# A change to a kernel

A Trainium2 kernel in raw Bass. Each change is traced through the code before it is run; then its result is given, and at the end why.

## The inputs

The reference program's inputs, by name, type and shape:

~~~text
x: float32 [1, 512, 512]
ctx_1024: float32 [1, 8192, 512]
L0_xattn_Wq: float32 [512, 512]
L0_xattn_bq: float32 [512]
L0_xattn_Wk: float32 [512, 512]
L0_xattn_bk: float32 [512]
L0_xattn_Wv: float32 [512, 512]
L0_xattn_bv: float32 [512]
L0_xattn_Wo: float32 [512, 512]
L0_xattn_bo: float32 [512]
L0_attn_w_qkv: float32 [512, 1536]
L0_attn_proj_matrix: float32 [16, 32, 128]
L0_attn_w_out: float32 [512, 512]
L0_attn_b_out: float32 [512]
L0_ffn_W1: float32 [2048, 512]
L0_ffn_b1: float32 [2048]
L0_ffn_W2: float32 [512, 2048]
L0_ffn_b2: float32 [512]
~~~

## The kernel

This version passes the check below. Parts that the changes do not touch are left out, as marked.

~~~python
from contextlib import ExitStack
import concourse.bass as bass
from concourse import mybir
F32 = mybir.dt.float32
F16 = mybir.dt.float16
BF16 = mybir.dt.bfloat16
ALU = mybir.AluOpType
ACT = mybir.ActivationFunctionType
AXX = mybir.AxisListType.X
RMAX = bass.bass_isa.ReduceOp.max
P = 128
E = 512
S = 512
KEYS = 8192
H = 16
D = E // H
HG = P // D
G = H // HG
KC = E // P
QT = S // P
CH = 1024
NCH = KEYS // CH
KB = CH // P
HALF = CH // 512
STEPS = NCH * G
PAIR = 2 * G
ROWS = 3 * D
SHIFT_UNIT = 64.0
SCALE = float(D) ** -0.5
FEAT = 128
FF = 2048
FT = FF // P
MAGIC = 1.5 * 2.0 ** 23
EPS = 1e-5
MX = [("MX", j, qt, kk) for j in range(HG) for qt in range(QT) for kk in range(HALF)]
PLAN = [MX[0:5], MX[5:10], MX[10:15], MX[15:20], MX[20:24], MX[24:28], MX[28:32], [("MB",)]]
SIDE = [("DN", 0), ("KP", 0), ("KP", 1), ("VP", 0), ("VP", 1)]
MX_END = 6
POOL_BLOCKS = 6
RING_P = 4
PER_STEP = sum(len(x) for x in PLAN)
FIRST = ([("KP0", m, h) for m in range(2) for h in range(HALF)]
         + [("XT", kc) for kc in range(KC)]
         + [("QP", g) for g in range(G)]
         + [("VP0", b) for b in range(KB)]
         + MX + [("MB",)])
BASE = len(FIRST)
def step_items(n):
    return PLAN if n + 1 < STEPS else [[] for row in PLAN]
def side_items(n):
    keep = {"DN": True, "KP": n + 2 < STEPS, "VP": n // G + 1 < NCH}
    return [x for x in SIDE if keep[x[0]]]
def first_item(n):
    return BASE + sum(len(r) for m in range(n) for r in step_items(m))
def cross_attention(nc, sb, ps, sem, ctx, t):
    Wk = sb("Wk", [P, KC, E], F32)
    Wv = sb("Wv", [P, KC, E], F32)
    bq = sb("bq", [P, G], F32)
    bk = sb("bk", [P, G], F32)
    ctxT = [sb(f"ctxT{i}", [P, KC, CH], F32) for i in range(2)]
    V = [sb(f"V{i}", [P, KB, E], F32) for i in range(2)]
    Wq = V[1][:, 0:KC, :]
    x = V[1][:, KC:KC + QT, :]
    Kpack = [sb(f"Kpack{g}", [P, HG, CH], F16) for g in range(G)]
    Qpack = sb("Qpack", [P, H, S], F16)
    kf = sb("kf", [P, CH], F32)
    KH = sb("KH", [P, CH], F16)
    KL = sb("KL", [P, CH], F16)
    probs = sb("probs", [P, RING_P, HG, S], F32)
    psum = sb("probs_sum", [P, HG, S], F32)
    ones = sb("ones", [P, D], F32)
    maxp = sb("maxp", [P, HG * QT, HALF], F32)
    cmax = sb("cmax", [P, HG * QT], F32)
    rmax = sb("rmax", [P, G, HG * QT], F32)
    mrep = sb("mrep", [P, QT, HG, D], F32)
    mq = [sb(f"mq{i}", [P, G, S], F16) for i in range(2)]
    drop = [sb(f"drop{i}", [P, S], F32) for i in range(2)]
    alpha = drop
    stats = sb("stats", [P, QT, 6], F32)
    mv = sb("mv", [P, QT, 2], F32)
    std = sb("std", [P, QT], F32)
    rstd = sb("rstd", [P, QT], F32)
    eps = t["eps"]
    ident, acc, den = t["ident"], t["acc"], t["den"]
    xn = probs[:, 0, :, :]
    xnT = probs[:, 1, :, :]
    qf = drop[1][:, :]
    packing = mrep[:, :, :, :].rearrange("p q j r -> p (q j r)").bitcast(F16)
    QH, QL = packing[:, 0:S], packing[:, S:2 * S]
    scores = [ps(f"scores{i}", [P, 2, S], F32) for i in range(2)]
    numer = ps("numer", [P, S], F32)
    side = ps("side", [P, S], F32)
    ring = [ps(f"ring{i}", [P, 512], F32) for i in range(2)]
    loaded = {k: sem(f"loaded_{k}") for k in ("x", "wk", "wq", "wv", "b")}
    ctx_loaded = [sem(f"ctx_loaded{i}") for i in range(2)]
    pool_setup = sem("pool_setup")
    ring_full = [sem(f"ring_full{i}") for i in range(2)]
    ring_free = [sem(f"ring_free{i}") for i in range(2)]
    side_full = sem("side_full")
    side_free = sem("side_free")
# ... lines 101 to 105 left out
    k_split = sem("k_split")
# ... lines 107 to 113 left out
    drop_ready = sem("drop_ready")
    alpha_ready = sem("alpha_ready")
    row_loaded = [sem(f"row_loaded{i}") for i in range(2)]
    scaled = sem("scaled")
    merged = sem("merged")
    pool_added = sem("pool_added")
    def slot(k):
        return k % 2
    def use(k, i, more=0):
        return k // 2 + more + (PER_STEP * PAIR // 2) * i
    def side_use(s, item, i, more=0):
        return (sum(len(side_items(n)) for n in range(s)) + side_items(s).index(item) + more
                + len(SIDE) * PAIR * i)
    def item_index(s, *item):
        if s is None:
            return FIRST.index(item)
        return first_item(s) + [it for row in step_items(s) for it in row].index(item)
    last_side = sum(len(side_items(n)) for n in range(STEPS)) + 1
    def loop(eng, body):
        turns = (NCH - 2) // 2
        with eng.Fori(0, turns) as i:
            for s in range(PAIR):
                body(s, i)
        for s in range(PAIR * turns, STEPS):
            body(s, 0)
    block = ctx.enter_context(nc.Block())
    @block.sync
    def _(sp):
        ctx_view = t["ctxT"].rearrange("(k p) n -> p k n", p=P)
        def pack_k(g):
            for j in range(HG):
                rows = slice(D * j, D * (j + 1))
                sp.dma_start(Kpack[g][0:D, j, :], KH[rows, :]).then_inc(k_packed[g], 16)
                sp.dma_start(Kpack[g][D:2 * D, j, :], KL[rows, :]).then_inc(k_packed[g], 16)
                sp.dma_start(Kpack[g][2 * D:3 * D, j, :], KH[rows, :]).then_inc(k_packed[g], 16)
        def shift_row(m_g, m_p, m_par):
            sp.dma_start(Qpack[ROWS:ROWS + 1, m_g * HG:(m_g + 1) * HG, :],
                         mq[m_p][0:P:D, m_g, :]).then_inc(row_loaded[m_par], 16)
        sp.dma_start(ctxT[0][:, :, :], ctx_view[:, :, 0:CH]).then_inc(ctx_loaded[0], 16)
        sp.dma_start(ctxT[1][:, :, :], ctx_view[:, :, CH:2 * CH]).then_inc(ctx_loaded[1], 16)
        for m in range(2):
            sp.wait_ge(k_split, m + 1)
            pack_k(m)
        for g in range(G):
            sp.wait_ge(q_split, g + 1)
            for j in range(HG):
                h, rows = g * HG + j, slice(D * j, D * (j + 1))
                sp.dma_start(Qpack[0:D, h, :], QH[rows, :]).then_inc(q_packed, 16)
                sp.dma_start(Qpack[D:2 * D, h, :], QH[rows, :]).then_inc(q_packed, 16)
                sp.dma_start(Qpack[2 * D:3 * D, h, :], QL[rows, :]).then_inc(q_packed, 16)
        k = item_index(None, "MB")
        sp.wait_ge(ring_free[slot(k)], use(k, 0, 2))
        shift_row(0, 0, 0)
        def step(s, i):
            g, c = s % G, s // G
            if s + 2 < STEPS:
                sp.wait_ge(k_split, s + 3 + PAIR * i)
                pack_k((s + 2) % G)
            if g == 2 and c + 2 < NCH:
                dst = ctxT[c % 2]
                cols = bass.ds(CH * (c + 2) + 2 * CH * i, CH)
                sp.dma_start(dst[:, :, :], ctx_view[:, :, cols]).then_inc(ctx_loaded[c % 2], 16)
            if s + 1 < STEPS:
                m = s + 1
                k = item_index(s, "MB")
                sp.wait_ge(ring_free[slot(k)], use(k, i, 2))
                shift_row(m % G, (m // G) % 2, m % 2)
        loop(sp, step)
    @block.gpsimd
    def _(pool):
        for name, w in (("wk", Wk), ("wq", Wq), ("wv", Wv)):
            pool.dma_start(w[:, :, :], t[name].rearrange("(k p) n -> p k n", p=P)).then_inc(loaded[name], 16)
        pool.memset(ident[:, :], 0.0).then_inc(pool_setup, 1)
        pool.wait_ge(pool_setup, 1)
        pool.affine_select(out=ident[:, :], in_=ident[:, :], compare_op=ALU.not_equal, fill=1.0,
                           base=0, pattern=[[-1, P]], channel_multiplier=1).then_inc(pool_setup, 1)
        def split_k():
            pool.tensor_tensor(KL[:, :], kf[:, :], KH[:, :], ALU.subtract).then_inc(k_split, 1)
        pool.sem_inc(pool_added, POOL_BLOCKS - 1)
        for half in range(HALF):
            k = item_index(None, "KP0", 0, half)
            pool.wait_ge(ring_free[slot(k)], use(k, 0, 2))
        split_k()
        for half in range(HALF):
            k = item_index(None, "KP0", 1, half)
            pool.wait_ge(ring_free[slot(k)], use(k, 0, 2))
        split_k()
        def step(s, i):
            g, c = s % G, s // G
            pool.wait_ge(alpha_ready, s + 1 + PAIR * i)
            pool.wait_ge(merged, s + 1 + PAIR * i)
            pool.tensor_tensor(acc[:, g, :], acc[:, g, :], alpha[s % 2][:, :], ALU.mult).then_inc(scaled, 1)
            pool.wait_ge(side_free, side_use(s, ("DN", 0), i, 2))
            pool.tensor_tensor(den[:, g, :], den[:, g, :], alpha[s % 2][:, :], ALU.mult).then_inc(scaled, 1)
            for b in range(1, POOL_BLOCKS):
                if b == 1:
                    pool.wait_ge(side_full, side_use(s, ("DN", 0), i, 1))
                for half in range(2):
                    pool.wait_ge(probs_ready[half], KB * s + b + 2 + KB * PAIR * i)
                first = probs[:, 0, :, :] if b == 1 else psum[:, :, :]
                if b > 1:
                    pool.wait_ge(pool_added, (POOL_BLOCKS - 1) * (s + 1) + b - 1 + (POOL_BLOCKS - 1) * PAIR * i)
                pool.tensor_tensor(psum[:, :, :], first, probs[:, b % RING_P, :, :], ALU.add).then_inc(pool_added, 1)
                if b == 3 and s + 2 < STEPS:
                    pool.wait_ge(side_free, side_use(s, ("KP", HALF - 1), i, 2))
                    split_k()
        loop(pool, step)
    @block.scalar
    def _(act):
        act.dma_start(x[:, :, :], t["x_in"].rearrange("(q p) n -> p q n", p=P)).then_inc(loaded["x"], 16)
        act.dma_start(bq[:, :], t["bq"]).then_inc(loaded["b"], 16)
        act.dma_start(bk[:, :], t["bk"]).then_inc(loaded["b"], 16)
        act.sem_inc(probs_ready[0], 1)
        act.sem_inc(probs_ready[1], 1)
        def free(instr, k):
            return instr.then_inc(ring_free[slot(k)], 1)
        def k_out(g, half, src):
            cols = slice(512 * half, 512 * (half + 1))
            act.activation(kf[:, cols], src[:, :], ACT.Identity, bias=bk[:, g:g + 1])
            return act.activation(KH[:, cols], src[:, :], ACT.Identity, bias=bk[:, g:g + 1])
        act.wait_ge(loaded["b"], 32)
        k = 0
        for it in FIRST:
            if it[0] == "KP0":
                _, m, half = it
                if m > 0:
                    act.wait_ge(k_packed[m - 1], 16 * 3 * HG)
                act.wait_ge(ring_full[slot(k)], use(k, 0, 1))
                free(k_out(m, half, ring[slot(k)]), k)
                if (m, half) == (1, HALF - 1):
                    act.wait_ge(norm, 2)
                    act.activation(std[:, :], mv[:, :, 1], ACT.Sqrt, bias=eps[:, 0:1]).then_inc(std_ready, 1)
            elif it[0] == "QP":
                g = it[1]
                if g > 0:
                    act.wait_ge(q_split, g)
                act.wait_ge(ring_full[slot(k)], use(k, 0, 1))
                free(act.activation(qf, ring[slot(k)][:, :], ACT.Identity, bias=bq[:, g:g + 1]), k)
            elif it[0] == "VP0":
                act.wait_ge(ring_full[slot(k)], use(k, 0, 1))
                free(act.activation(V[0][:, it[1], :], ring[slot(k)][:, :], ACT.Copy), k)
            k += 1
        act.wait_ge(drop_ready, 1)
        act.activation(alpha[0][:, :], drop[0][:, :], ACT.Exp, scale=SHIFT_UNIT * SCALE).then_inc(alpha_ready, 1)
        def step(s, i):
            g, c = s % G, s // G
            for b in range(KB):
                for half in range(2):
                    act.wait_ge(scores_ready[half], KB * s + b + 1 + KB * PAIR * i)
                    if half == 0:
                        act.wait_ge(probs_used, KB * s + b + 1 + KB * PAIR * i)
                        before = (b - RING_P) % KB
                        if before < POOL_BLOCKS:
                            of_this = max(before, 1) if b >= RING_P else 0
                            act.wait_ge(pool_added, (POOL_BLOCKS - 1) * (s + 1 + PAIR * i) + of_this)
                        else:
                            act.wait_ge(side_full, side_use(s, ("DN", 0), i, 1))
                    act.activation(probs[:, b % RING_P, 2 * half:2 * half + 2, :], scores[half][:, :, :], ACT.Exp,
                                   scale=SCALE).then_inc(probs_ready[half], 1)
                it = SIDE[(b + 1) // 2] if b % 2 else None
                if it in side_items(s):
                    act.wait_ge(side_full, side_use(s, it, i, 1))
                    if it[0] == "KP":
                        if it[1] == 0:
                            m = s + 1
                            act.wait_ge(k_packed[m % G], 16 * 3 * HG * (m // G + 1) + 2 * 16 * 3 * HG * i)
                        k_out((s + 2) % G, it[1], side).then_inc(side_free, 1)
                    else:
                        act.activation(V[(c + 1) % 2][:, 2 * g + it[1], :], side[:, :], ACT.Copy).then_inc(side_free, 1)
            if s + 1 < STEPS:
                act.wait_ge(drop_ready, s + 2 + PAIR * i)
                act.wait_ge(scaled, 2 * (s + 1) + 2 * PAIR * i)
                act.activation(alpha[(s + 1) % 2][:, :], drop[(s + 1) % 2][:, :], ACT.Exp,
                               scale=SHIFT_UNIT * SCALE).then_inc(alpha_ready, 1)
        loop(act, step)
    @block.vector
    def _(dve):
        dve.memset(ones[:, :], 1.0)
        for g in range(G):
            dve.memset(Kpack[g][ROWS:ROWS + 1, :, :], SHIFT_UNIT)
        dve.memset(eps[:, :], EPS).then_inc(norm, 1)
        dve.memset(acc[:, :, :], 0.0)
        dve.memset(den[:, :, :], 0.0)
        dve.memset(psum[:, :, :], 0.0)
        for b in range(POOL_BLOCKS, KB):
            dve.memset(probs[:, b % RING_P, :, :], 0.0)
        dve.memset(rmax[:, :, :], -3.0e38)
        dve.memset(mq[1][:, :, :], 60000.0).then_inc(merged, 1)
        dve.wait_ge(loaded["x"], 16)
        for q in range(QT):
            dve.bn_stats(stats[:, q, :], x[:, q, :]).then_inc(max_chain, 1)
# ... lines 305 to 312 left out
            ins = dve.tensor_scalar(xn[:, q, :], x[:, q, :], mv[:, q, 0:1], rstd[:, q:q + 1],
                                    ALU.subtract, ALU.mult)
        ins.then_inc(xn_ready, 1)
        chain = [QT + 1]
        def free(instr, k):
            return instr.then_inc(ring_free[slot(k)], 1)
        def max_part(it, k, i):
            _, j, qt, kk = it
            dve.wait_ge(ring_full[slot(k)], use(k, i, 1))
            free(dve.reduce_max(maxp[:, j * QT + qt, kk:kk + 1], ring[slot(k)][:, :], axis=AXX), k)
        def running_max(g, k_last, i, turn):
            dve.wait_ge(ring_free[slot(k_last)], use(k_last, i, 2))
            dve.wait_ge(ring_free[slot(k_last - 1)], use(k_last - 1, i, 2))
            dve.reduce_max(cmax[:, :], maxp[:, :, :], axis=AXX).then_inc(max_parts, 1)
            dve.wait_ge(max_parts, 2 * turn + 1 + 2 * PAIR * i)
            dve.tensor_tensor(rmax[:, g, :], rmax[:, g, :], cmax[:, :], ALU.max).then_inc(max_parts, 1)
            dve.wait_ge(max_parts, 2 * turn + 2 + 2 * PAIR * i)
            spread = rmax[:, g, :].rearrange("p (j q) -> p q j", j=HG).unsqueeze(3).broadcast_to([P, QT, HG, D])
            dve.tensor_copy(mrep[:, :, :, :], spread).then_inc(mrep_ready, 1)
        def shift(m_g, m_p, m_par, k, i, turn):
            dve.wait_ge(ring_full[slot(k)], use(k, i, 1))
            free(dve.tensor_scalar(mq[m_p][:, m_g, :], ring[slot(k)][:, :], -1.0 / SHIFT_UNIT, None, ALU.mult), k)
            dve.wait_ge(ring_free[slot(k)], use(k, i, 2))
            if turn is not None:
                dve.wait_ge(alpha_ready, turn + PAIR * i)
            dve.tensor_tensor(drop[m_par][:, :], mq[m_p][:, m_g, :], mq[1 - m_p][:, m_g, :],
                              ALU.subtract).then_inc(drop_ready, 1)
        for k, it in enumerate(FIRST):
            if it[0] == "XT":
                dve.wait_ge(ring_full[slot(k)], use(k, 0, 1))
                free(dve.tensor_copy(xnT[:, it[1], :], ring[slot(k)][:, :]), k)
            elif it[0] == "QP":
# ... lines 345 to 354 left out
            elif it[0] == "MB":
                dve.wait_ge(q_packed, 16 * 3 * H)
                running_max(0, k_last, 0, 0)
                shift(0, 0, 0, k, 0, None)
        def denominators(s, i):
            dve.wait_ge(side_full, side_use(s, ("DN", 0), i, 1) if s < STEPS else last_side)
            gb = (s - 1) % G
            dve.tensor_tensor(den[:, gb, :], den[:, gb, :], side[:, :], ALU.add).then_inc(side_free, 1)
        def step(s, i):
            g, c = s % G, s // G
            m = s + 1
            k = first_item(s)
            k_last = None
            for b, row in enumerate(step_items(s)):
                for n, it in enumerate(row):
                    if it[0] == "MX":
                        max_part(it, k, i)
                        k_last = k
                        if (b, n) == (0, 2):
                            denominators(s, i)
                    elif it[0] == "MB":
                        shift(m % G, (m // G) % 2, m % 2, k, i, s + 1)
                    k += 1
                if b == 0 and not row:
                    denominators(s, i)
                if b == MX_END and k_last is not None:
                    running_max(m % G, k_last, i, m)
            dve.wait_ge(probs_used, KB * (s + 1) + RING_P + KB * PAIR * i)
            dve.wait_ge(scaled, 2 * (s + 1) + 2 * PAIR * i)
            dve.tensor_tensor(acc[:, g, :], acc[:, g, :], numer[:, :], ALU.add).then_inc(merged, 1)
        loop(dve, step)
        denominators(STEPS, 0)
    @block.tensor
    def _(pe):
# ... lines 389 to 392 left out
        def claim(k, i):
            pe.wait_ge(ring_free[slot(k)], use(k, i, 1))
            return ring[slot(k)]
        def full(instr, k):
            instr.then_inc(ring_full[slot(k)], 1)
        def k_product(g, src, half, k, i):
            out = claim(k, i)
            for kc in range(KC):
                ins = pe.matmul(out[:, :], Wk[:, kc, g * P:(g + 1) * P], src[:, kc, 512 * half:512 * (half + 1)],
                                start=kc == 0, stop=kc == KC - 1)
            full(ins, k)
        def v_product(src, kb, k, i):
            out = claim(k, i)
            for kc in range(KC):
                ins = pe.matmul(out[:, :], src[:, kc, kb * P:(kb + 1) * P], Wv[:, kc, :],
                                start=kc == 0, stop=kc == KC - 1)
            full(ins, k)
        def max_product(g, it, k, i):
            _, j, qt, kk = it
            out = claim(k, i)
            full(pe.matmul(out[:, :], Qpack[0:ROWS, g * HG + j, qt * P:(qt + 1) * P],
                           Kpack[g][0:ROWS, j, 512 * kk:512 * (kk + 1)], start=True, stop=True), k)
        def max_rows(k, i, turn):
            pe.wait_ge(mrep_ready, turn + PAIR * i)
            out = claim(k, i)
            for qt in range(QT):
                ins = pe.matmul(out[:, qt * P:(qt + 1) * P], mrep[:, qt, :, :].rearrange("p j r -> p (j r)"),
                                ident[:, :], start=True, stop=True)
            full(ins, k)
        pe.wait_ge(loaded["wk"], 16)
        pe.wait_ge(ctx_loaded[0], 16)
        for k, it in enumerate(FIRST):
            if it[0] == "KP0":
                k_product(it[1], ctxT[0], it[2], k, 0)
            elif it[0] == "XT":
                if it[1] == 0:
                    pe.wait_ge(xn_ready, 1)
# ... lines 430 to 443 left out
                full(ins, k)
            elif it[0] == "VP0":
                if it[1] == 0:
                    pe.wait_ge(loaded["wv"], 16)
                v_product(ctxT[0], it[1], k, 0)
            elif it[0] == "MX":
                if it[1:] == (0, 0, 0):
                    pe.wait_ge(q_packed, 16 * 3 * H)
# ... lines 452 to 455 left out
        def denominators(s, i):
            pe.wait_ge(side_free, side_use(s, ("DN", 0), i, 1) if s < STEPS else last_side)
            for b in range(POOL_BLOCKS, KB + 1):
                if b == KB:
                    pe.wait_ge(pool_added, (POOL_BLOCKS - 1) * (s + 1 + PAIR * i))
                tile = psum if b == KB else probs[:, b % RING_P, :, :]
                for j in range(HG):
                    ins = pe.matmul(side[D * j:D * (j + 1), :], ones[:, :], tile[:, j, :],
                                    start=b == POOL_BLOCKS, stop=b == KB)
            ins.then_inc(side_full, 1)
        def weigh(s, b, i):
            c, g = s // G, s % G
            for half in range(2):
                pe.wait_ge(probs_ready[half], KB * s + b + 2 + KB * PAIR * i)
            if b == 0:
                pe.wait_ge(merged, s + 1 + PAIR * i)
            for j in range(HG):
                h = g * HG + j
                ins = pe.matmul(numer[D * j:D * (j + 1), :], V[c % 2][:, b, h * D:(h + 1) * D],
                                probs[:, b % RING_P, j, :], start=b == 0, stop=b == KB - 1)
            ins.then_inc(probs_used, 1)
        def step(s, i):
            c, g = s // G, s % G
            m, m2 = s + 1, s + 2
            pe.wait_ge(row_loaded[s % 2], 16 * (s // 2 + 1) + 16 * (PAIR // 2) * i)
            def item(it, k):
                if it[0] == "MX":
                    if it[1:] == (0, 0, 0):
                        pe.wait_ge(k_packed[m % G], 16 * 3 * HG * (m // G + 1) + 2 * 16 * 3 * HG * i)
                    max_product(m % G, it, k, i)
                else:
                    max_rows(k, i, s + 2)
            def side_product(it, kc):
                if kc == 0:
                    pe.wait_ge(side_free, side_use(s, it, i, 1))
                if it[0] == "KP":
                    cc, kg, half = m2 // G, m2 % G, it[1]
                    if kc == 0 and half == 0:
                        pe.wait_ge(ctx_loaded[cc % 2], 16 * (cc // 2 + 1) + 16 * i)
                    ins = pe.matmul(side[:, :], Wk[:, kc, kg * P:(kg + 1) * P],
                                    ctxT[cc % 2][:, kc, 512 * half:512 * (half + 1)], start=kc == 0, stop=kc == KC - 1)
                else:
                    cc, kb = c + 1, 2 * g + it[1]
                    if kc == 0 and it[1] == 0:
                        pe.wait_ge(ctx_loaded[cc % 2], 16 * (cc // 2 + 1) + 16 * i)
                    ins = pe.matmul(side[:, :], ctxT[cc % 2][:, kc, kb * P:(kb + 1) * P], Wv[:, kc, :],
                                    start=kc == 0, stop=kc == KC - 1)
                if kc == KC - 1:
                    ins.then_inc(side_full, 1)
            k = first_item(s)
            for b, row in enumerate(step_items(s)):
                todo = list(zip(row, range(k, k + len(row))))
                k += len(row)
                for half in range(2):
                    pe.wait_ge(probs_ready[half], KB * s + b + 1 + KB * PAIR * i)
                    for jj in range(2):
                        j = 2 * half + jj
                        ins = pe.matmul(scores[half][:, jj, :], Kpack[g][0:ROWS + 1, j, b * P:(b + 1) * P],
                                        Qpack[0:ROWS + 1, g * HG + j, :], start=True, stop=True)
                    ins.then_inc(scores_ready[half], 1)
                    if todo and todo[0][0][0] == "MX":
                        item(*todo.pop(0))
                if b == 0:
                    denominators(s, i)
                else:
                    weigh(s, b - 1, i)
                if todo:
                    item(*todo.pop(0))
                it = SIDE[b // 2 + 1]
                for kc in range(KC // 2):
                    if it in side_items(s):
                        side_product(it, KC // 2 * (b % 2) + kc)
                    if todo:
                        item(*todo.pop(0))
            weigh(s, KB - 1, i)
# ... lines 531 to 534 left out
    ident, acc, den, eps = t["ident"], t["acc"], t["den"], t["eps"]
# ... lines 536 to 616 left out
    def _(sp):
        sp.dma_start(x[:, :, :], t["x_in"].rearrange("(q p) n -> p q n", p=P)).then_inc(w_loaded["x"], 16)
        sp.dma_start(bv[:, :], t["bv"]).then_inc(w_loaded["bv"], 16)
        sp.dma_start(Wo[:, :, :], t["wo"].rearrange("(k p) n -> p k n", p=P)).then_inc(w_loaded["wo"], 16)
        sp.dma_start(bo[:, :], t["bo"].partition_broadcast(P)).then_inc(w_loaded["bo"], 16)
        sp.dma_start(Wqkv[:, :, :], t["wqkv"].rearrange("(k p) n -> p k n", p=P)).then_inc(w_loaded["wqkv"], 16)
        sp.dma_start(proj[:, :, :], t["proj"].rearrange("(g j) d f -> (j d) g f", j=HG)).then_inc(w_loaded["proj"], 16)
        sp.dma_start(W1[:, :, :], t["w1T"].rearrange("(k p) n -> p k n", p=P)).then_inc(w_loaded["w1"], 16)
        sp.dma_start(W2[:, :, :], t["w2T"].rearrange("(k p) n -> p k n", p=P)).then_inc(w_loaded["w2"], 16)
        sp.dma_start(Wout[:, :, :], t["wout"].rearrange("(k p) n -> p k n", p=P)).then_inc(w_loaded["wout"], 16)
        sp.dma_start(bout[:, :], t["bout"].partition_broadcast(P)).then_inc(w_loaded["bout"], 16)
        sp.dma_start(b1[:, :], t["b1"]).then_inc(w_loaded["b1"], 16)
        sp.dma_start(b2[:, :], t["b2"].partition_broadcast(P)).then_inc(w_loaded["b2"], 16)
        out_view = t["out"].rearrange("(q p) n -> p q n", p=P)
        for q in range(QT):
            sp.wait_ge(out_ready, q + 1)
            sp.dma_start(out_view[:, q, :], xn[:, q, :]).then_inc(stored, 16)
        sp.wait_ge(stored, 16 * QT)
    @block.gpsimd
    def _(pool):
        pool.wait_ge(w_loaded["x"], 16)
        pool.wait_ge(w_loaded["bo"], 16)
        for q in range(QT):
            ins = pool.tensor_tensor(x[:, q, :], x[:, q, :], bo[:, :], ALU.add)
        ins.then_inc(xb_ready, 1)
        pool.tensor_copy(identb[:, :], ident[:, :])
        pool.memset(vones[:, :, :, D:D + 1], 1.0).then_inc(w_step, 1)
        pool.wait_ge(w_abs, 2)
        pool.partition_all_reduce(wmax[:, 2:4], wmax[:, 0:2], P, RMAX).then_inc(w_all, 1)
        pool.wait_ge(w_scale, 1)
        n = 1
        for w, wq, inv, rows in ((W1, W1q, small[:, 2:3], KC), (W2, W2q, small[:, 3:4], FT)):
            width = 8192 // rows
            for r in range(0, rows, rows // 4):
                v = w[:, r:r + rows // 4, :]
                pool.tensor_scalar(v, v, inv, MAGIC, ALU.mult, ALU.add).then_inc(w_step, 1)
                pool.wait_ge(w_step, n + 1)
                pool.tensor_scalar(v, v, MAGIC - 127.0, MAGIC + 127.0, ALU.max, ALU.min).then_inc(w_step, 1)
                pool.wait_ge(w_step, n + 2)
                n += 2
                pool.tensor_scalar(wq[:, r:r + rows // 4, :], v, -MAGIC, None, ALU.add).then_inc(w_quant, 1)
        pool.wait_ge(w_loaded["bout"], 16)
        pool.wait_ge(x_new, 1)
        for q in range(QT):
            ins = pool.tensor_tensor(x[:, q, :], x[:, q, :], bout[:, :], ALU.add)
        ins.then_inc(xb_ready, 1)
        pool.wait_ge(y_range, 1)
        pool.partition_all_reduce(small[:, 6:8], small[:, 4:6], P, RMAX).then_inc(y_all, 1)
        pool.wait_ge(w_loaded["b2"], 16)
        pool.wait_ge(x_new, 2)
        for q in range(QT):
            ins = pool.tensor_tensor(x[:, q, :], x[:, q, :], b2[:, :], ALU.add)
        ins.then_inc(xb_ready, 1)
        pool.wait_ge(h_range, 1)
        pool.partition_all_reduce(small[:, 16:18], small[:, 14:16], P, RMAX).then_inc(h_all, 1)
    @block.scalar
    def _(act):
        act.wait_ge(stat_ready, 1)
        act.activation(std[:, :], mv[:, :, 1], ACT.Sqrt, bias=eps[:, 0:1]).then_inc(std_ready, 1)
        for k in range(3 * G):
            act.wait_ge(qkv_full, k + 1)
            src = bank[k % 4]
            if k < G:
                dst = qT[:, k, :]
            elif k < 2 * G:
                dst = kT[:, k - G, :]
            else:
                dst = vones[:, k - 2 * G, :, 0:D]
                src = src[:, :].rearrange("p (h d) -> p h d", d=D)
            act.activation(dst, src if k >= 2 * G else src[:, :], ACT.Copy).then_inc(qkv_out, 1)
        for hd in range(H):
            act.wait_ge(q_scores, hd + 1)
            if hd > 0:
                act.wait_ge(q_feats, hd)
            act.activation(feat[0], bank[0][:, :], ACT.Exp).then_inc(q_acts, 1)
            act.activation(feat[1], bank[0][:, :], ACT.Relu).then_inc(q_acts, 1)
            act.wait_ge(k_scores, hd + 1)
            if hd > 0:
                act.wait_ge(k_feats, hd)
            act.activation(feat[2], bank[1][:, :], ACT.Exp).then_inc(k_acts, 1)
            act.activation(feat[3], bank[1][:, :], ACT.Relu).then_inc(k_acts, 1)
        act.wait_ge(stat_ready, 2)
        act.activation(std[:, :], mv[:, :, 1], ACT.Sqrt, bias=eps[:, 0:1]).then_inc(std_ready, 1)
        act.wait_ge(w_loaded["b1"], 16)
        act.wait_ge(w_scale, 2)
        for f in range(FT):
            act.wait_ge(h_full, f + 1)
            act.activation(h[:, f // 4, (f % 4) * S:(f % 4 + 1) * S], bank[f % 4][:, :], ACT.Gelu,
                           bias=b1[:, f:f + 1], scale=small[:, 13:14]).then_inc(h_ready, 1)
# ... lines 706 to 708 left out
        def link(ins):
            chain[0] += 1
            ins.then_inc(own, 1)
            dve.wait_ge(own, chain[0])
# ... lines 713 to 755 left out
        for kc in range(KC):
# ... lines 757 to 765 left out
        def elu(hd, dst, a, acts, out_sem):
            dve.wait_ge(acts, 2 * hd + 2)
            dve.scalar_tensor_tensor(dst, feat[a], 1.0, feat[a + 1], ALU.min, ALU.add).then_inc(out_sem, 1)
# ... lines 769 to 798 left out
        for kc in range(KC):
# ... lines 800 to 837 left out
        for kc in range(KC):
# ... lines 839 to 895 left out
        for kc in range(KC):
# ... lines 897 to 916 left out
def program(nc, t, stop_after=None):
    with ExitStack() as outer:
        def makers(ctx):
            def sb(name, shape, dt):
                return ctx.enter_context(nc.sbuf_tensor(name, shape, dt))
            def ps(name, shape):
                return ctx.enter_context(nc.psum_tensor(name, shape, F32))
            def sem(name):
                return ctx.enter_context(nc.semaphore(name))
            return sb, (lambda name, shape, dt=F32: ps(name, shape)), sem
        sb, _, sem = makers(outer)
        t["ident"] = sb("ident", [P, P], F32)
        t["acc"] = sb("acc", [P, G, S], F32)
        t["den"] = sb("den", [P, G, S], F32)
# ... lines 931 to 937 left out
def kernel(**inputs):
# ... lines 939 to 942 left out
    def columns(v):
        return np.ascontiguousarray(v.reshape(-1, P).T)
# ... lines 945 to 956 left out
    for name, v in host.items():
        arrays[f"in_{name}"] = np.ascontiguousarray(v)
        t[name] = nc.dram_tensor(f"in_{name}", v.shape, mybir.dt.from_np(v.dtype), kind="ExternalInput").ap()
    t["out"] = nc.dram_tensor("out", (S, E), F32, kind="ExternalOutput").ap()
# ... lines 961 to 964 left out
~~~

## The check

Each version is built for the chip and then run in the instruction-level simulator with its race detector on. The run must end, and the outputs must be finite and agree with the reference within bounds. A version can fail by a data race, a semaphore race, a deadlock, NaN or inf, wrong values, a read of memory that it has not written, or a refusal by the build. The simulator fills memory that was never written with NaN and refuses most reads of bytes that still belong to an earlier tile. The race detector takes semaphore waits and drains, with what follows from them, as order. Queue order serves between TensorE's matmuls and transposes, except in the row-tile case below; on another engine it does not order a compute instruction's write after an earlier compute instruction's read, whatever the distance. It also counts as data races, when nothing orders them, two engines on one PSUM bank and 32-partition quadrant, reads included; two matmuls from different row tiles of one tiling mode into one bank and quadrant; and two Pool instructions in which different Q7 cores both read or both write the same 16 partitions, the cores being counted from each operand's start partition. A wait on an engine's compute instruction covers its earlier compute instructions. Most reads of SBUF or PSUM bytes last written under another tensor's name are refused, padding included.

## Change 1, to the kernel above

~~~diff
--- before.py
+++ after.py
@@ -27,6 +27,11 @@
 ROWS = 3 * D
 SHIFT_UNIT = 64.0
 SCALE = float(D) ** -0.5
+PIECE = CH // G
+PIECES = KEYS // PIECE
+AHEAD = G + 2
+W_UNIT = 256.0
+TERMS = [(0, 0), (0, 1), (1, 0)]
 FEAT = 128
 FF = 2048
 FT = FF // P
@@ -39,10 +44,12 @@
 POOL_BLOCKS = 6
 RING_P = 4
 PER_STEP = sum(len(x) for x in PLAN)
-FIRST = ([("KP0", m, h) for m in range(2) for h in range(HALF)]
+FIRST = ([("KP0", 0, h) for h in range(HALF)]
+         + [("VP0", b) for b in range(KB // 2)]
+         + [("KP0", 1, h) for h in range(HALF)]
+         + [("VP0", b) for b in range(KB // 2, KB)]
          + [("XT", kc) for kc in range(KC)]
          + [("QP", g) for g in range(G)]
-         + [("VP0", b) for b in range(KB)]
          + MX + [("MB",)])
 BASE = len(FIRST)
 def step_items(n):
@@ -53,17 +60,18 @@
 def first_item(n):
     return BASE + sum(len(r) for m in range(n) for r in step_items(m))
 def cross_attention(nc, sb, ps, sem, ctx, t):
-    Wk = sb("Wk", [P, KC, E], F32)
-    Wv = sb("Wv", [P, KC, E], F32)
+    Wk = [sb(f"Wk{i}", [P, KC, E], F16) for i in range(2)]
+    Wv = [sb(f"Wv{i}", [P, KC, E], F16) for i in range(2)]
     bq = sb("bq", [P, G], F32)
     bk = sb("bk", [P, G], F32)
-    ctxT = [sb(f"ctxT{i}", [P, KC, CH], F32) for i in range(2)]
+    ctxT = [[sb(f"ctxT{i}{part}", [P, KC, CH], F16) for part in range(2)] for i in range(2)]
+    raw = sb("raw", [P, KC, PIECE], F32)
     V = [sb(f"V{i}", [P, KB, E], F32) for i in range(2)]
     Wq = V[1][:, 0:KC, :]
     x = V[1][:, KC:KC + QT, :]
     Kpack = [sb(f"Kpack{g}", [P, HG, CH], F16) for g in range(G)]
     Qpack = sb("Qpack", [P, H, S], F16)
-    kf = sb("kf", [P, CH], F32)
+    kf = sb("kf", [P, 512], F32)
     KH = sb("KH", [P, CH], F16)
     KL = sb("KL", [P, CH], F16)
     probs = sb("probs", [P, RING_P, HG, S], F32)
@@ -73,7 +81,8 @@
     cmax = sb("cmax", [P, HG * QT], F32)
     rmax = sb("rmax", [P, G, HG * QT], F32)
     mrep = sb("mrep", [P, QT, HG, D], F32)
-    mq = [sb(f"mq{i}", [P, G, S], F16) for i in range(2)]
+    mq = sb("mq", [P, G, S], F16)
+    mq_new = [sb(f"mq_new{i}", [P, S], F16) for i in range(2)]
     drop = [sb(f"drop{i}", [P, S], F32) for i in range(2)]
     alpha = drop
     stats = sb("stats", [P, QT, 6], F32)
@@ -82,6 +91,7 @@
     rstd = sb("rstd", [P, QT], F32)
     eps = t["eps"]
     ident, acc, den = t["ident"], t["acc"], t["den"]
+    raw_w = {"wk": probs[:, 2, :, :], "wv": probs[:, 3, :, :]}
     xn = probs[:, 0, :, :]
     xnT = probs[:, 1, :, :]
     qf = drop[1][:, :]
@@ -92,8 +102,13 @@
     side = ps("side", [P, S], F32)
     ring = [ps(f"ring{i}", [P, 512], F32) for i in range(2)]
     loaded = {k: sem(f"loaded_{k}") for k in ("x", "wk", "wq", "wv", "b")}
-    ctx_loaded = [sem(f"ctx_loaded{i}") for i in range(2)]
+    raw_loaded = sem("raw_loaded")
+    ctx_high = sem("ctx_high")
+    ctx_split = sem("ctx_split")
+    w_high = sem("w_high")
+    w_split = sem("w_split")
     pool_setup = sem("pool_setup")
+    cleared = sem("cleared")
     ring_full = [sem(f"ring_full{i}") for i in range(2)]
     ring_free = [sem(f"ring_free{i}") for i in range(2)]
     side_full = sem("side_full")
@@ -146,14 +161,20 @@
                 sp.dma_start(Kpack[g][0:D, j, :], KH[rows, :]).then_inc(k_packed[g], 16)
                 sp.dma_start(Kpack[g][D:2 * D, j, :], KL[rows, :]).then_inc(k_packed[g], 16)
                 sp.dma_start(Kpack[g][2 * D:3 * D, j, :], KH[rows, :]).then_inc(k_packed[g], 16)
-        def shift_row(m_g, m_p, m_par):
+        def shift_row(m_g, m_par):
             sp.dma_start(Qpack[ROWS:ROWS + 1, m_g * HG:(m_g + 1) * HG, :],
-                         mq[m_p][0:P:D, m_g, :]).then_inc(row_loaded[m_par], 16)
-        sp.dma_start(ctxT[0][:, :, :], ctx_view[:, :, 0:CH]).then_inc(ctx_loaded[0], 16)
-        sp.dma_start(ctxT[1][:, :, :], ctx_view[:, :, CH:2 * CH]).then_inc(ctx_loaded[1], 16)
+                         mq_new[m_par][0:P:D, :]).then_inc(row_loaded[m_par], 16)
+        def load_piece(n, i):
+            if n > 0:
+                sp.wait_ge(ctx_split, n + PAIR * i)
+            cols = bass.ds(PIECE * n + PIECE * PAIR * i, PIECE)
+            sp.dma_start(raw[:, :, :], ctx_view[:, :, cols]).then_inc(raw_loaded, 16)
+        for n in range(G + 1):
+            load_piece(n, 0)
         for m in range(2):
-            sp.wait_ge(k_split, m + 1)
+            sp.wait_ge(k_split, HALF * (m + 1))
             pack_k(m)
+            load_piece(G + 1 + m, 0)
         for g in range(G):
             sp.wait_ge(q_split, g + 1)
             for j in range(HG):
@@ -163,41 +184,48 @@
                 sp.dma_start(Qpack[2 * D:3 * D, h, :], QL[rows, :]).then_inc(q_packed, 16)
         k = item_index(None, "MB")
         sp.wait_ge(ring_free[slot(k)], use(k, 0, 2))
-        shift_row(0, 0, 0)
+        shift_row(0, 0)
         def step(s, i):
-            g, c = s % G, s // G
             if s + 2 < STEPS:
-                sp.wait_ge(k_split, s + 3 + PAIR * i)
+                sp.wait_ge(k_split, HALF * (s + 3 + PAIR * i))
                 pack_k((s + 2) % G)
-            if g == 2 and c + 2 < NCH:
-                dst = ctxT[c % 2]
-                cols = bass.ds(CH * (c + 2) + 2 * CH * i, CH)
-                sp.dma_start(dst[:, :, :], ctx_view[:, :, cols]).then_inc(ctx_loaded[c % 2], 16)
+            if s + AHEAD + 1 < PIECES:
+                load_piece(s + AHEAD + 1, i)
             if s + 1 < STEPS:
                 m = s + 1
                 k = item_index(s, "MB")
                 sp.wait_ge(ring_free[slot(k)], use(k, i, 2))
-                shift_row(m % G, (m // G) % 2, m % 2)
+                shift_row(m % G, m % 2)
         loop(sp, step)
     @block.gpsimd
     def _(pool):
-        for name, w in (("wk", Wk), ("wq", Wq), ("wv", Wv)):
-            pool.dma_start(w[:, :, :], t[name].rearrange("(k p) n -> p k n", p=P)).then_inc(loaded[name], 16)
+        for name, w in (("wk", raw_w["wk"]), ("wv", raw_w["wv"]), ("wq", Wq)):
+            pool.dma_start(w, t[name].rearrange("(k p) n -> p k n", p=P)).then_inc(loaded[name], 16)
         pool.memset(ident[:, :], 0.0).then_inc(pool_setup, 1)
         pool.wait_ge(pool_setup, 1)
         pool.affine_select(out=ident[:, :], in_=ident[:, :], compare_op=ALU.not_equal, fill=1.0,
                            base=0, pattern=[[-1, P]], channel_multiplier=1).then_inc(pool_setup, 1)
-        def split_k():
-            pool.tensor_tensor(KL[:, :], kf[:, :], KH[:, :], ALU.subtract).then_inc(k_split, 1)
+        def split_k(half):
+            cols = slice(512 * half, 512 * (half + 1))
+            pool.tensor_tensor(KL[:, cols], kf[:, :], KH[:, cols], ALU.subtract).then_inc(k_split, 1)
+        pool.memset(acc[:, :, :], 0.0)
+        pool.memset(den[:, :, :], 0.0)
+        pool.memset(psum[:, :, :], 0.0)
+        pool.memset(rmax[:, :, :], -3.0e38)
+        pool.memset(mq[:, :, :], 60000.0).then_inc(cleared, 1)
         pool.sem_inc(pool_added, POOL_BLOCKS - 1)
         for half in range(HALF):
             k = item_index(None, "KP0", 0, half)
             pool.wait_ge(ring_free[slot(k)], use(k, 0, 2))
-        split_k()
+            split_k(half)
         for half in range(HALF):
             k = item_index(None, "KP0", 1, half)
             pool.wait_ge(ring_free[slot(k)], use(k, 0, 2))
-        split_k()
+            split_k(half)
+        pool.wait_ge(w_split, 2)
+        for b in range(POOL_BLOCKS, KB):
+            ins = pool.memset(probs[:, b % RING_P, :, :], 0.0)
+        ins.then_inc(cleared, 1)
         def step(s, i):
             g, c = s % G, s // G
             pool.wait_ge(alpha_ready, s + 1 + PAIR * i)
@@ -214,9 +242,10 @@
                 if b > 1:
                     pool.wait_ge(pool_added, (POOL_BLOCKS - 1) * (s + 1) + b - 1 + (POOL_BLOCKS - 1) * PAIR * i)
                 pool.tensor_tensor(psum[:, :, :], first, probs[:, b % RING_P, :, :], ALU.add).then_inc(pool_added, 1)
-                if b == 3 and s + 2 < STEPS:
-                    pool.wait_ge(side_free, side_use(s, ("KP", HALF - 1), i, 2))
-                    split_k()
+                if b in (2, 4) and s + 2 < STEPS:
+                    half = b // 2 - 1
+                    pool.wait_ge(side_free, side_use(s, ("KP", half), i, 2))
+                    split_k(half)
         loop(pool, step)
     @block.scalar
     def _(act):
@@ -229,18 +258,34 @@
             return instr.then_inc(ring_free[slot(k)], 1)
         def k_out(g, half, src):
             cols = slice(512 * half, 512 * (half + 1))
-            act.activation(kf[:, cols], src[:, :], ACT.Identity, bias=bk[:, g:g + 1])
-            return act.activation(KH[:, cols], src[:, :], ACT.Identity, bias=bk[:, g:g + 1])
+            act.activation(kf[:, :], src[:, :], ACT.Identity, bias=bk[:, g:g + 1], scale=1.0 / W_UNIT)
+            return act.activation(KH[:, cols], src[:, :], ACT.Identity, bias=bk[:, g:g + 1], scale=1.0 / W_UNIT)
+        def v_out(dst, src):
+            return act.activation(dst, src, ACT.Copy, scale=1.0 / W_UNIT)
+        def piece_high(n, i):
+            act.wait_ge(raw_loaded, 16 * (n + 1) + 16 * PAIR * i)
+            at = PIECE * (n % G)
+            act.activation(ctxT[n // G % 2][0][:, :, at:at + PIECE], raw[:, :, :], ACT.Copy).then_inc(ctx_high, 1)
+        for name, w in (("wk", Wk), ("wv", Wv)):
+            act.wait_ge(loaded[name], 16)
+            act.activation(w[0][:, :, :], raw_w[name], ACT.Copy, scale=W_UNIT).then_inc(w_high, 1)
+            if name == "wk":
+                for n in range(G):
+                    piece_high(n, 0)
         act.wait_ge(loaded["b"], 32)
         k = 0
         for it in FIRST:
             if it[0] == "KP0":
                 _, m, half = it
-                if m > 0:
+                if m > 0 and half == 0:
                     act.wait_ge(k_packed[m - 1], 16 * 3 * HG)
+                if m > 0 or half > 0:
+                    act.wait_ge(k_split, HALF * m + half)
                 act.wait_ge(ring_full[slot(k)], use(k, 0, 1))
                 free(k_out(m, half, ring[slot(k)]), k)
                 if (m, half) == (1, HALF - 1):
+                    for n in range(G, AHEAD):
+                        piece_high(n, 0)
                     act.wait_ge(norm, 2)
                     act.activation(std[:, :], mv[:, :, 1], ACT.Sqrt, bias=eps[:, 0:1]).then_inc(std_ready, 1)
             elif it[0] == "QP":
@@ -251,7 +296,7 @@
                 free(act.activation(qf, ring[slot(k)][:, :], ACT.Identity, bias=bq[:, g:g + 1]), k)
             elif it[0] == "VP0":
                 act.wait_ge(ring_full[slot(k)], use(k, 0, 1))
-                free(act.activation(V[0][:, it[1], :], ring[slot(k)][:, :], ACT.Copy), k)
+                free(v_out(V[0][:, it[1], :], ring[slot(k)][:, :]), k)
             k += 1
         act.wait_ge(drop_ready, 1)
         act.activation(alpha[0][:, :], drop[0][:, :], ACT.Exp, scale=SHIFT_UNIT * SCALE).then_inc(alpha_ready, 1)
@@ -277,9 +322,12 @@
                         if it[1] == 0:
                             m = s + 1
                             act.wait_ge(k_packed[m % G], 16 * 3 * HG * (m // G + 1) + 2 * 16 * 3 * HG * i)
+                        act.wait_ge(k_split, HALF * (s + 2 + PAIR * i) + it[1])
                         k_out((s + 2) % G, it[1], side).then_inc(side_free, 1)
                     else:
-                        act.activation(V[(c + 1) % 2][:, 2 * g + it[1], :], side[:, :], ACT.Copy).then_inc(side_free, 1)
+                        v_out(V[(c + 1) % 2][:, 2 * g + it[1], :], side[:, :]).then_inc(side_free, 1)
+                if b == 2 and s + AHEAD < PIECES:
+                    piece_high(s + AHEAD, i)
             if s + 1 < STEPS:
                 act.wait_ge(drop_ready, s + 2 + PAIR * i)
                 act.wait_ge(scaled, 2 * (s + 1) + 2 * PAIR * i)
@@ -292,13 +340,19 @@
         for g in range(G):
             dve.memset(Kpack[g][ROWS:ROWS + 1, :, :], SHIFT_UNIT)
         dve.memset(eps[:, :], EPS).then_inc(norm, 1)
-        dve.memset(acc[:, :, :], 0.0)
-        dve.memset(den[:, :, :], 0.0)
-        dve.memset(psum[:, :, :], 0.0)
-        for b in range(POOL_BLOCKS, KB):
-            dve.memset(probs[:, b % RING_P, :, :], 0.0)
-        dve.memset(rmax[:, :, :], -3.0e38)
-        dve.memset(mq[1][:, :, :], 60000.0).then_inc(merged, 1)
+        dve.sem_inc(merged, 1)
+        def piece_low(n, i):
+            dve.wait_ge(ctx_high, n + 1 + PAIR * i)
+            at = PIECE * (n % G)
+            high, low = (part[:, :, at:at + PIECE] for part in ctxT[n // G % 2])
+            dve.tensor_tensor(low, raw[:, :, :], high, ALU.subtract).then_inc(ctx_split, 1)
+        for n, (name, w) in enumerate((("wk", Wk), ("wv", Wv))):
+            dve.wait_ge(w_high, n + 1)
+            dve.scalar_tensor_tensor(w[1][:, :, :], raw_w[name], W_UNIT, w[0][:, :, :], ALU.mult,
+                                     ALU.subtract).then_inc(w_split, 1)
+            if name == "wk":
+                for k in range(G):
+                    piece_low(k, 0)
         dve.wait_ge(loaded["x"], 16)
         for q in range(QT):
             dve.bn_stats(stats[:, q, :], x[:, q, :]).then_inc(max_chain, 1)
@@ -313,6 +367,9 @@
             ins = dve.tensor_scalar(xn[:, q, :], x[:, q, :], mv[:, q, 0:1], rstd[:, q:q + 1],
                                     ALU.subtract, ALU.mult)
         ins.then_inc(xn_ready, 1)
+        for n in range(G, AHEAD):
+            piece_low(n, 0)
+        dve.wait_ge(cleared, 2)
         chain = [QT + 1]
         def free(instr, k):
             return instr.then_inc(ring_free[slot(k)], 1)
@@ -329,14 +386,15 @@
             dve.wait_ge(max_parts, 2 * turn + 2 + 2 * PAIR * i)
             spread = rmax[:, g, :].rearrange("p (j q) -> p q j", j=HG).unsqueeze(3).broadcast_to([P, QT, HG, D])
             dve.tensor_copy(mrep[:, :, :, :], spread).then_inc(mrep_ready, 1)
-        def shift(m_g, m_p, m_par, k, i, turn):
+        def shift(m_g, m_par, k, i, turn):
             dve.wait_ge(ring_full[slot(k)], use(k, i, 1))
-            free(dve.tensor_scalar(mq[m_p][:, m_g, :], ring[slot(k)][:, :], -1.0 / SHIFT_UNIT, None, ALU.mult), k)
+            free(dve.tensor_scalar(mq_new[m_par][:, :], ring[slot(k)][:, :], -1.0 / SHIFT_UNIT, None, ALU.mult), k)
             dve.wait_ge(ring_free[slot(k)], use(k, i, 2))
             if turn is not None:
-                dve.wait_ge(alpha_ready, turn + PAIR * i)
-            dve.tensor_tensor(drop[m_par][:, :], mq[m_p][:, m_g, :], mq[1 - m_p][:, m_g, :],
+                dve.wait_ge(scaled, 2 * (turn - 1) + 2 * PAIR * i)
+            dve.tensor_tensor(drop[m_par][:, :], mq_new[m_par][:, :], mq[:, m_g, :],
                               ALU.subtract).then_inc(drop_ready, 1)
+            dve.tensor_copy(mq[:, m_g, :], mq_new[m_par][:, :])
         for k, it in enumerate(FIRST):
             if it[0] == "XT":
                 dve.wait_ge(ring_full[slot(k)], use(k, 0, 1))
@@ -355,7 +413,7 @@
             elif it[0] == "MB":
                 dve.wait_ge(q_packed, 16 * 3 * H)
                 running_max(0, k_last, 0, 0)
-                shift(0, 0, 0, k, 0, None)
+                shift(0, 0, k, 0, None)
         def denominators(s, i):
             dve.wait_ge(side_full, side_use(s, ("DN", 0), i, 1) if s < STEPS else last_side)
             gb = (s - 1) % G
@@ -373,10 +431,12 @@
                         if (b, n) == (0, 2):
                             denominators(s, i)
                     elif it[0] == "MB":
-                        shift(m % G, (m // G) % 2, m % 2, k, i, s + 1)
+                        shift(m % G, m % 2, k, i, s + 2)
                     k += 1
                 if b == 0 and not row:
                     denominators(s, i)
+                if b == 3 and s + AHEAD < PIECES:
+                    piece_low(s + AHEAD, i)
                 if b == MX_END and k_last is not None:
                     running_max(m % G, k_last, i, m)
             dve.wait_ge(probs_used, KB * (s + 1) + RING_P + KB * PAIR * i)
@@ -395,18 +455,21 @@
             return ring[slot(k)]
         def full(instr, k):
             instr.then_inc(ring_full[slot(k)], 1)
-        def k_product(g, src, half, k, i):
-            out = claim(k, i)
-            for kc in range(KC):
-                ins = pe.matmul(out[:, :], Wk[:, kc, g * P:(g + 1) * P], src[:, kc, 512 * half:512 * (half + 1)],
-                                start=kc == 0, stop=kc == KC - 1)
-            full(ins, k)
-        def v_product(src, kb, k, i):
-            out = claim(k, i)
-            for kc in range(KC):
-                ins = pe.matmul(out[:, :], src[:, kc, kb * P:(kb + 1) * P], Wv[:, kc, :],
-                                start=kc == 0, stop=kc == KC - 1)
-            full(ins, k)
+        def k_products(out, g, chunk, half, part=(0, 1)):
+            todo = [(kc, a, b) for kc in range(KC) for a, b in TERMS]
+            n = len(todo) // part[1]
+            for kc, a, b in todo[n * part[0]:n * part[0] + n]:
+                ins = pe.matmul(out[:, :], Wk[a][:, kc, g * P:(g + 1) * P],
+                                ctxT[chunk % 2][b][:, kc, 512 * half:512 * (half + 1)],
+                                start=(kc, a, b) == todo[0], stop=(kc, a, b) == todo[-1])
+            return ins
+        def v_products(out, chunk, kb, part=(0, 1)):
+            todo = [(kc, a, b) for kc in range(KC) for a, b in TERMS]
+            n = len(todo) // part[1]
+            for kc, a, b in todo[n * part[0]:n * part[0] + n]:
+                ins = pe.matmul(out[:, :], ctxT[chunk % 2][a][:, kc, kb * P:(kb + 1) * P], Wv[b][:, kc, :],
+                                start=(kc, a, b) == todo[0], stop=(kc, a, b) == todo[-1])
+            return ins
         def max_product(g, it, k, i):
             _, j, qt, kk = it
             out = claim(k, i)
@@ -419,11 +482,12 @@
                 ins = pe.matmul(out[:, qt * P:(qt + 1) * P], mrep[:, qt, :, :].rearrange("p j r -> p (j r)"),
                                 ident[:, :], start=True, stop=True)
             full(ins, k)
-        pe.wait_ge(loaded["wk"], 16)
-        pe.wait_ge(ctx_loaded[0], 16)
         for k, it in enumerate(FIRST):
             if it[0] == "KP0":
-                k_product(it[1], ctxT[0], it[2], k, 0)
+                if it[1] == 0:
+                    pe.wait_ge(w_split, 1)
+                    pe.wait_ge(ctx_split, (it[2] + 1) * G // HALF)
+                full(k_products(claim(k, 0), it[1], 0, it[2]), k)
             elif it[0] == "XT":
                 if it[1] == 0:
                     pe.wait_ge(xn_ready, 1)
@@ -444,8 +508,8 @@
                 full(ins, k)
             elif it[0] == "VP0":
                 if it[1] == 0:
-                    pe.wait_ge(loaded["wv"], 16)
-                v_product(ctxT[0], it[1], k, 0)
+                    pe.wait_ge(w_split, 2)
+                full(v_products(claim(k, 0), 0, it[1]), k)
             elif it[0] == "MX":
                 if it[1:] == (0, 0, 0):
                     pe.wait_ge(q_packed, 16 * 3 * H)
@@ -485,22 +549,19 @@
                     max_product(m % G, it, k, i)
                 else:
                     max_rows(k, i, s + 2)
-            def side_product(it, kc):
-                if kc == 0:
+            def side_products(it, part):
+                first, last = part[0] == 0, part[0] == part[1] - 1
+                if first:
                     pe.wait_ge(side_free, side_use(s, it, i, 1))
                 if it[0] == "KP":
-                    cc, kg, half = m2 // G, m2 % G, it[1]
-                    if kc == 0 and half == 0:
-                        pe.wait_ge(ctx_loaded[cc % 2], 16 * (cc // 2 + 1) + 16 * i)
-                    ins = pe.matmul(side[:, :], Wk[:, kc, kg * P:(kg + 1) * P],
-                                    ctxT[cc % 2][:, kc, 512 * half:512 * (half + 1)], start=kc == 0, stop=kc == KC - 1)
+                    if first and it[1] == 0:
+                        pe.wait_ge(ctx_split, G * (m2 // G + 1) + PAIR * i)
+                    ins = k_products(side, m2 % G, m2 // G, it[1], part)
                 else:
-                    cc, kb = c + 1, 2 * g + it[1]
-                    if kc == 0 and it[1] == 0:
-                        pe.wait_ge(ctx_loaded[cc % 2], 16 * (cc // 2 + 1) + 16 * i)
-                    ins = pe.matmul(side[:, :], ctxT[cc % 2][:, kc, kb * P:(kb + 1) * P], Wv[:, kc, :],
-                                    start=kc == 0, stop=kc == KC - 1)
-                if kc == KC - 1:
+                    if first and it[1] == 0:
+                        pe.wait_ge(ctx_split, G * (c + 1) + g + 1 + PAIR * i)
+                    ins = v_products(side, c + 1, 2 * g + it[1], part)
+                if last:
                     ins.then_inc(side_full, 1)
             k = first_item(s)
             for b, row in enumerate(step_items(s)):
@@ -522,9 +583,9 @@
                 if todo:
                     item(*todo.pop(0))
                 it = SIDE[b // 2 + 1]
-                for kc in range(KC // 2):
+                for part in range(2):
                     if it in side_items(s):
-                        side_product(it, KC // 2 * (b % 2) + kc)
+                        side_products(it, (2 * (b % 2) + part, 4))
                     if todo:
                         item(*todo.pop(0))
             weigh(s, KB - 1, i)
~~~

### Trace

1. The diff, hunk by hunk.
 - Constants: PIECE = 1024/4 = 256, PIECES = 32, AHEAD = 6, W_UNIT, TERMS. FIRST is reordered.
 - Buffers: Wk, Wv and ctxT become fp16 high/low pairs. `raw` [P,4,256] is new, kf shrinks to [P,512], and mq becomes one buffer plus two `mq_new`. raw_w aliases probs slots 2 and 3.
 - Semaphores: ctx_loaded goes. raw_loaded, ctx_high, ctx_split, w_high, w_split and cleared arrive.
 - SP: load_piece replaces the chunk loads, and k_split is counted in halves.
 - Pool: takes over the memsets and splits K by halves.
 - ACT: W_UNIT scale, piece_high, k_split waits.
 - DVE: piece_low, weight lows, `cleared` wait, shift through mq_new.
 - PE: 12 fp16 matmuls per product, with waits on ctx_split and w_split.

2. Space per partition. Wk and Wv are 2·4096 B each, as before (8192 B each). ctxT is 4·8192 = 32768 B, as before. Raw adds 4096 and kf gives back 2048. The mq family was 8192 and is now 4096 + 2048, giving back 2048. The net is 0 bytes, so the SBUF sum does not move.

3. FIRST. The length is 2+4+2+4+4+4+32+1 = 53, as before. Positions: KP0(0,·) = 0,1; VP0 0–3 = 2–5; KP0(1,·) = 6,7; VP0 4–7 = 8–11; XT = 12–15; QP = 16–19; MX = 20–51; MB = 52. All consumers find k by enumeration or FIRST.index, so `use(k, 0, 2)` follows the new order. ACT frees 0–11, DVE 12–15, ACT 16–19, each in the order in which PE claims them. The ring counts agree.

4. Weights. Pool loads wk into probs[:, 2] and wv into probs[:, 3], both [P,4,512], matching [P,KC,E]. ACT waits `loaded[name]`, writes w[0] and increments w_high. DVE waits w_high n+1, writes w[1] and increments w_split. Does Pool's memset of slots 2 and 3 overtake those readers? `pool.wait_ge(w_split, 2)` covers both DVE reads and, through w_high, the ACT reads. The scalar_tensor_tensor has an immediate scalar and SBUF inputs starting at partition 0, which VectorE may take.

5. Moved memsets. Pool writes acc, den, psum, rmax and mq, then increments cleared; the last probs memset brings cleared to 2. DVE waits `cleared` 2 before it uses rmax or mq. PE reads psum only after row_loaded[0], which follows DVE's shift, so it follows that wait as well. `dve.sem_inc(merged, 1)` no longer certifies acc, but Pool's first multiply waits alpha_ready, which comes after drop_ready and thus after `cleared` 2. These accesses are ordered.

6. kf with one half. In FIRST, ACT writes kf for (0,0). For (0,1) it waits k_split 1, for (1,0) k_split 2 and k_packed[0], for (1,1) k_split 3. Pool issues split_k after ring_free of each half, giving k_split 1, 2, 3, 4. No wait needs a split that itself needs the waiting instruction. In step s, ACT waits 2(s+2)+it[1]: 4 and 5 at s = 0, which are the splits of the preceding halves. KP 0 and KP 1 are drained at b = 1+2 = 3 and 5 on ACT, and Pool splits at its b = 2 and 4. ACT's KP 1 needs Pool's b = 2 block, which needs probs block 2 ready, already issued by ACT. That is consistent.

7. The raw buffer, first trips. The SP lines are `for n in range(G + 1): load_piece(n, 0)`, hence n = 0..4, with `sp.wait_ge(ctx_split, n + PAIR * i)` for n > 0.
 - ACT runs piece_high 0..3 between the wk and wv conversions: raw_loaded ≥ 16, 32, 48, 64.
 - DVE runs piece_low 0..3 after Wk's low part: ctx_high ≥ 1..4, leaving ctx_split = 4.
 - SP then passes ctx_split ≥ 4 and loads piece 4, giving raw_loaded = 80.
 Each overwrite of raw waits for DVE's read, and DVE's read follows ACT's through ctx_high. There is no race here.

8. First PE products. KP0(0,0) waits w_split 1 and ctx_split (0+1)·4//2 = 2; KP0(0,1) waits ctx_split 4. Both are reached. VP0 0 waits w_split 2; DVE reaches it after piece_low(3), and ACT's wv conversion comes before its KP0 work. PE proceeds through position 7.

9. Pieces 4 and 5. The SP lines are:
 `sp.wait_ge(k_split, HALF * (m + 1))`, `pack_k(m)`, `load_piece(G + 1 + m, 0)`.
 At m = 0: k_split 2 is reached and K group 0 is packed. Then load_piece(5, 0) waits ctx_split ≥ 5. SP stands there until piece_low(4) has run.

10. Who runs piece_low(4)? On DVE, pieces 0..3 come first, then `dve.wait_ge(loaded["x"], 16)`, bn_stats, the left-out lines, `xn[:, q, :]` from `rstd`, `ins.then_inc(xn_ready, 1)`, and only then `for n in range(G, AHEAD): piece_low(n, 0)`. So piece 4's low half stands behind the normalisation, which needs rstd and therefore std.

11. Who produces std? On ACT, at (m, half) == (1, 1):
 `for n in range(G, AHEAD): piece_high(n, 0)`, then `act.wait_ge(norm, 2)`, then the Sqrt with `.then_inc(std_ready, 1)`.
 The loop covers n = 4 and n = 5. piece_high(4) waits raw_loaded 80, reached in step 7. piece_high(5) waits raw_loaded 16·6 = 96. That sixth load is SP's load_piece(5).

12. Do these waits close a cycle?
 - ACT at piece_high(5) needs raw_loaded 96 from SP.
 - SP's load of piece 5 needs ctx_split 5 from DVE's piece_low(4).
 - DVE's piece_low(4) is queued after xn, which needs rstd from std.
 - std comes from ACT's Sqrt, queued after piece_high(5).
 DVE's std_ready wait lies in the left-out lines 305 to 312, which the diff leaves alone. rstd is needed by the printed xn instruction, std is written by ACT alone, and std_ready is incremented only there in this function's printed lines. A passing parent has to wait there, since otherwise rstd would be computed from unordered bytes. No other printed line increments ctx_split or raw_loaded.

13. Can another schedule open the cycle? raw is single, and the load of piece 5 is fixed behind ctx_split 5. Each engine stops at an unmet wait in its own queue. The initial DMAs may finish in any order without changing these counts: ctx_split stays at 4 and raw_loaded at 80. PE may run VP0 4..7 partly, but ACT no longer drains the ring. PE can then not claim further, and would in any case wait for xn_ready at XT.

14. Remaining places. In the loop, at s = 0, ACT handles piece 6 at b = 2 and DVE at b = 3, while SP loads piece 7 after pack_k(2). raw_loaded per two-chunk turn grows by 16·8 and ctx_split by 8, as the `PAIR * i` terms ask. In shift, mq_new[m_par] is rewritten two steps later, after row_loaded of that parity has been consumed by PE at the earlier step. `scaled` 2(turn−1) with turn = s+2 covers Pool's reads of drop[m_par] from step s−1, two alphas back, with margin. Parts of start and stop over 12 matmuls split 3 per quarter: `start` at the first and `stop` at the last of the list. None of these is reached before the stop.

15. Weighing. The cycle ACT → SP → DVE → ACT is met in the setup, on every schedule, before any output. No race was found ahead of it. The one unprinted link is DVE's std_ready wait, which the data flow requires. The forecast is a hang.

Verdict before the run: it deadlocks (chance of passing: 3 in 100).

### Result

The version deadlocked.

~~~text
DeadlockException: Deadlock detected!
simulate(): machine quiescent with 55 timeline(s) still parked — deadlock:
  core 0 I-1187: parked on SemWait { wait: SyncWait { sync_type: semaphore, id: 105, ant_name: Some("raw_loaded"), wait_mode: sem_ge_imm, wait_value: Some(96), wait_reg: None }, receive_overhead_ns: 8 }
  core 0 I-2629: parked on SemWait { wait: SyncWait { sync_type: semaphore, id: 119, ant_name: Some("std_ready"), wait_mode: sem_ge_imm, wait_value: Some(1), wait_reg: None }, receive_overhead_ns: 7 }
[cut]
~~~

## Trying a fix

Steps 9 to 12 found this cycle: I-1187's `raw_loaded` 96 is `piece_high(5)`, I-2629's `std_ready` 1 DVE's normalisation; the list is cut. Sqrt must precede both `piece_high` calls. Separately, `shift` overwrites `mq` after an unfenced read; it needs a `drop_ready` wait.

~~~diff
--- before.py
+++ after.py
@@ -285,8 +285,8 @@
                 free(k_out(m, half, ring[slot(k)]), k)
                 if (m, half) == (1, HALF - 1):
+                    act.wait_ge(norm, 2)
+                    act.activation(std[:, :], mv[:, :, 1], ACT.Sqrt, bias=eps[:, 0:1]).then_inc(std_ready, 1)
                     for n in range(G, AHEAD):
                         piece_high(n, 0)
-                    act.wait_ge(norm, 2)
-                    act.activation(std[:, :], mv[:, :, 1], ACT.Sqrt, bias=eps[:, 0:1]).then_inc(std_ready, 1)
             elif it[0] == "QP":
                 g = it[1]
@@ -395,4 +395,5 @@
             dve.tensor_tensor(drop[m_par][:, :], mq_new[m_par][:, :], mq[:, m_g, :],
                               ALU.subtract).then_inc(drop_ready, 1)
+            dve.wait_ge(drop_ready, 1 if turn is None else turn + PAIR * i)
             dve.tensor_copy(mq[:, m_g, :], mq_new[m_par][:, :])
         for k, it in enumerate(FIRST):
~~~

Sqrt now needs only `norm` 2, so `xn` finishes, `piece_low(4)` raises `ctx_split` to 5, and piece 5 loads. The second edit orders the `mq` write after the subtraction's read: `drop_ready` reaches 1 in setup and `s + 2 + PAIR * i` in each step, matching `turn`. No buffer or count changes. The remaining risk is a fault in left-out lines or a later loop fault that the deadlock hid. Chance of passing: 82 in 100.

The patched version passed the check.

The run confirms the cure; it was not repeated on a chip. "Sqrt must precede both" is too strict: `piece_high(4)` waits only for the fifth load, so it could stay in front. "In each step" leaves out the last one, which has no `shift`. That DVE waits for `std_ready` before `xn`, and that `norm` reaches 2 without the Sqrt, rests on left-out lines. The `drop_ready` hunk was not run alone.

## Why change 1 failed

An engine runs its queue in order, so an unmet wait holds everything behind it. Before the change, ACT had no wait of its own on a context load before the Sqrt; its `ring_full` waits needed only the first chunk, which SP loaded without waiting. A chip would hang as well: the Trainium skill's page "Debugging Trainium Hangs" names an unsatisfiable set of semaphore waits as a cause.

The trace in hindsight. The forecast of a hang was right, and by the real cause. Steps 9 to 12 decided it.

Step 6 is false in "drained at b = 1+2 = 3 and 5": `SIDE[(b + 1) // 2] if b % 2` gives KP 0 at b = 1 and KP 1 at b = 3. KP 1 still follows the ACT block that Pool's b = 2 needs, so the step's conclusion stands.

Step 14 passed over one place in `shift`: `tensor_copy` writes `mq[:, m_g, :]` right after a `tensor_tensor` reads it, on DVE with no wait between. By the check's rule that is a data race, which the deadlock came before. The patched version adds a `drop_ready` wait there; the code with the cycle cured but without that wait was not run.

To carry over. When waits are placed before a producer on the same queue, follow each wait, the last trip of a loop included, through every queue that must move to meet it, and check that none of them first needs that producer.
